# A change to a kernel

A Trainium2 kernel in Tile for eight cores. Each change is traced through the code before it is run; then its result is given, and at the end why.

## The inputs

From the reference program:

~~~python
kernel_name = 'mk_metaformer_d2_conv_nchw128_67af74'
~~~

The reference program's inputs, by name, type and shape, before any split over the cores:

~~~text
x: bfloat16 [4, 128, 128, 128]
L0_conv_w_off: bfloat16 [18, 128, 3, 3]
L0_conv_w_conv: bfloat16 [128, 128, 3, 3]
L0_ffn_router_w: bfloat16 [128, 8]
L0_ffn_router_b: bfloat16 [8]
L0_ffn_expert_w: bfloat16 [8, 128, 128]
L0_ffn_expert_b: bfloat16 [8, 128]
L1_conv_alphas: bfloat16 [128, 128]
L1_conv_betas: bfloat16 [128, 128]
L1_ffn_gate_w: bfloat16 [64, 128]
L1_ffn_gate_b: bfloat16 [64]
L1_ffn_weight1: bfloat16 [64, 129, 512]
L1_ffn_weight2: bfloat16 [64, 513, 128]
~~~

## The kernel

This version passes the check below. Parts that the changes do not touch are left out, as marked.

~~~python
import heapq
from contextlib import ExitStack
import concourse.bass as bass
import concourse.tile as tile
from concourse import mybir
from concourse.libnrt import ArmIdentity, get_dma_mask_from_physical
F32 = mybir.dt.float32
F16 = mybir.dt.float16
BF16 = mybir.dt.bfloat16
ALU = mybir.AluOpType
ACT = mybir.ActivationFunctionType
AX = mybir.AxisListType
I32 = mybir.dt.int32
U32 = mybir.dt.uint32
_STAGE = 4
_FAR = -16.0
NB = 9
NJ = 11
GW = 132
XW = 136
def input_shard_spec():
    ex = ("core_a", "core_b", "hbm")
    return {"L1_ffn_weight1": (ex, None, None), "L1_ffn_weight2": (ex, None, None)}
def kernel(tc, ins, outs):
    nc = tc.nc
    es = ExitStack()
    with es:
        _body(tc, nc, ins, outs, es)
def _affine_eq(nc, t, base, pattern, cm, fill):
    nc.gpsimd.affine_select(out=t, in_=t, compare_op=ALU.not_equal, fill=fill,
                            base=base, pattern=pattern, channel_multiplier=cm)
def _body(tc, nc, ins, outs, es):
    out = outs[0]
    x = ins["x"]
    pid = nc.partition_id()
    half = nc.snap(pid % 2) if hasattr(nc, "snap") else pid % 2
    img = nc.snap(pid // 2) if hasattr(nc, "snap") else pid // 2
    const = es.enter_context(tc.tile_pool(name="const", bufs=1))
    big = es.enter_context(tc.tile_pool(name="big", bufs=1))
    PSUM = bass.MemoryType.PSUM
    nc.scalar.preload_act_table_set("natural_log_exp_and_others")
    x1 = big.tile([128, 65 * 128], F16, name="x1", tag="A")
    ident = const.tile([128, 128], F16, name="ident")
    cmat = const.tile([128, 128], F16, name="cmat")
    ones = const.tile([128, 1], BF16, name="ones")
    epsc = const.tile([128, 2], F32, name="epsc")
    CE = const.tile([128, 8, 128], F16, name="CE")
    CR = const.tile([128, 8], F16, name="CR")
    rb8 = const.tile([128, 8], F32, name="rb8")
    EB = const.tile([128, 128], F16, name="EB")
    CA = const.tile([128, 128], F16, name="CA")
    GC = const.tile([128, 64], F16, name="GC")
    R = const.tile([128, 128], F16, name="R")
    wgt8 = const.tile([128, 8], F32, name="wgt8")
    identb = const.tile([128, 128], BF16, name="identb")
    gate_groups = [range(0, 4), range(4, 8), range(8, 12), range(12, 17)]
    rows_of = [(4 * c, 4) for c in range(16)] + [(64, 1)]
    dr = es.enter_context(tc.tile_pool(name="dr", bufs=1, space=bass.MemoryType.DRAM))
    gds = [dr.tile([n, 2, 8, 128], F16, name=f"gd{c}") for c, (l0, n) in enumerate(rows_of)]
    def gate_group(cs, pool, psum, dma=nc.sync):
        l0 = rows_of[cs[0]][0]
        T = sum(rows_of[c][1] for c in cs)
        st = {}
        def t3(name, n=8):
            return pool.tile([128, T, n], F32, name=name, tag=f"{name}_{T}")
        def qa(c):
            r0, n = rows_of[c]
            xc = psum()
            nc.tensor.matmul(xc[:, 0:128 * n], cmat[:], x1[:, r0 * 128:(r0 + n) * 128], start=True, stop=True)
            def later():
                sq = pool.tile([128, 512], BF16, name="gsq")
                nc.scalar.activation(out=sq[:, 0:128 * n], in_=xc[:, 0:128 * n], func=ACT.Square)
                st[c] = sq
            return later
        def qb(c):
            r0, n = rows_of[c]
            if "ls" not in st:
                st["ls"] = t3("ls", 9)
            sm = psum()
            smv = sm[:, 0:n * 9].rearrange("p (t k) -> p t k", k=9)
            for t in range(n):
                nc.tensor.matmul(smv[:, t, 0:1], st[c][:, 128 * t:128 * t + 128], ones[:], start=True, stop=True)
                nc.tensor.matmul(smv[:, t, 1:9], x1[:, (r0 + t) * 128:(r0 + t + 1) * 128], CR[:], start=True, stop=True)
            return lambda: nc.vector.tensor_copy(out=st["ls"][:, r0 - l0:r0 - l0 + n, :], in_=smv)
        def g2():
            rs = t3("rs", 1)
            nc.scalar.activation(out=rs[:], in_=st["ls"][:, :, 0:1], func=ACT.Ln, bias=epsc[:, 1:2])
            nc.scalar.activation(out=rs[:], in_=rs[:], func=ACT.Exp, scale=-0.5)
            st["rs"] = rs
        def g3():
            v = nc.vector
            wbc = wgt8[:].unsqueeze(1).to_broadcast([128, T, 8])
            bc = [128, T, 8]
            lo = t3("lo")
            v.tensor_tensor(out=lo[:], in0=st["ls"][:, :, 1:9], in1=st["rs"][:].to_broadcast(bc), op=ALU.mult)
            v.tensor_tensor(out=lo[:], in0=lo[:], in1=rb8[:].unsqueeze(1).to_broadcast(bc), op=ALU.add)
            m1 = t3("m1", 1)
            v.tensor_reduce(out=m1[:], in_=lo[:], axis=AX.X, op=ALU.max)
            lc = t3("lc")
            v.tensor_tensor(out=lc[:], in0=lo[:], in1=m1[:].to_broadcast(bc), op=ALU.subtract)
            oh, cur, mx = [], lc, None
            for r in range(2):
                eq = t3("eq")
                if r == 0:
                    v.scalar_tensor_tensor(out=eq[:], in0=cur[:], scalar=0.0, in1=wbc, op0=ALU.is_equal, op1=ALU.mult)
                else:
                    mx = t3("mx", 1)
                    v.tensor_reduce(out=mx[:], in_=cur[:], axis=AX.X, op=ALU.max)
                    v.tensor_tensor(out=eq[:], in0=cur[:], in1=mx[:].to_broadcast(bc), op=ALU.is_equal)
                    v.tensor_tensor(out=eq[:], in0=eq[:], in1=wbc, op=ALU.mult)
                wm = t3("wm", 1)
                v.tensor_reduce(out=wm[:], in_=eq[:], axis=AX.X, op=ALU.max)
                o = t3(f"oh{r}")
                v.tensor_tensor(out=o[:], in0=eq[:], in1=wm[:].to_broadcast(bc), op=ALU.is_equal)
                oh.append(o)
                if r == 0:
                    l2 = t3("lo")
                    v.scalar_tensor_tensor(out=l2[:], in0=o[:], scalar=-1e30, in1=lc[:], op0=ALU.mult, op1=ALU.add)
                    cur = l2
            st["oh"], st["mx"] = oh, mx
        def g4():
            e2 = t3("e2", 1)
            nc.scalar.activation(out=e2[:], in_=st["mx"][:], func=ACT.Exp)
            st["e2"] = e2
        def g5():
            e2, oh = st["e2"], st["oh"]
            den = t3("den", 1)
            nc.vector.tensor_scalar(out=den[:], in0=e2[:], scalar1=1.0, scalar2=None, op0=ALU.add)
            nc.vector.reciprocal(out=den[:], in_=den[:])
            bc = [128, T, 8]
            ga = t3("ga")
            v = nc.gpsimd
            v.tensor_tensor(out=ga[:], in0=oh[1][:], in1=e2[:].to_broadcast(bc), op=ALU.mult)
            v.tensor_tensor(out=ga[:], in0=ga[:], in1=oh[0][:], op=ALU.add)
            gc = pool.tile([128, T, 2, 8], F16, name="gc", tag=f"gc_{T}")
            v.tensor_tensor(out=ga[:], in0=ga[:], in1=den[:].to_broadcast(bc), op=ALU.mult)
            v.tensor_copy(out=gc[:, :, 1], in_=ga[:])
            v.tensor_tensor(out=gc[:, :, 0], in0=ga[:], in1=st["rs"][:].to_broadcast(bc), op=ALU.mult)
            st["gc"] = gc
        def g6(j):
            n = min(8, T - 8 * j)
            gtp = psum(F16)
            nc.tensor.transpose(gtp[0:16 * n, 0:128], st["gc"][:, 8 * j:8 * j + n].rearrange("p t a e -> p (t a e)"), ident[:])
            def later():
                gt = pool.tile([128, 128], F16, name="gt")
                nc.vector.tensor_copy(out=gt[0:16 * n, :], in_=gtp[0:16 * n, 0:128])
                for c in cs:
                    r0, m = rows_of[c]
                    o = r0 - l0 - 8 * j
                    if 0 <= o < n:
                        dma.dma_start(out=gds[c][:].rearrange("t a e w -> (t a e) w"), in_=gt[16 * o:16 * (o + m), :])
            return later
        return ([(lambda c=c: qa(c)) for c in cs], [(lambda c=c: qb(c)) for c in cs],
                [g2, g3, g4, g5] + [(lambda j=j: g6(j)) for j in range((T + 7) // 8)])
    order = [7, 8, 9, 6, 10, 5, 11, 4, 12, 3, 16, 13, 2, 14, 1, 15, 0]
    NPRE = 2
    pre = es.enter_context(tc.tile_pool(name="pre", bufs=1))
    gTs = [pre.tile([128, 512], F16, name=f"gT{i}") for i in range(4)]
    gbpre = [pre.tile([128, 4, 8, 128], F16, name=f"gbp{i}") for i in range(NPRE)]
    def gate_load(c, gb):
        n = rows_of[c][1]
        nc.sync.dma_start(out=gb[:, 0:n].rearrange("p t e w -> p t (e w)"),
                          in_=gds[c][:, 0].rearrange("t e w -> t (e w)").partition_broadcast(128))
        nc.sync.dma_start(out=gTs[order.index(c) % 4][0:8, 0:128 * n].rearrange("e (t w) -> e t w", w=128),
                          in_=gds[c][:, 1].rearrange("t e w -> e t w"))
    def prefetch():
        for i in range(NPRE):
            gate_load(order[i], gbpre[i])
    with ExitStack() as ph:
        xp = ph.enter_context(tc.tile_pool(name="xp", bufs=1))
        ph0 = ph
        ph = ph0.enter_context(ExitStack())
        wk = ph.enter_context(tc.tile_pool(name="wk", bufs=2))
        gp = ph.enter_context(tc.tile_pool(name="gp", bufs=3))
        ps_s = ph.enter_context(tc.tile_pool(name="ps_s", bufs=2, space=PSUM))
        ps_g = ph.enter_context(tc.tile_pool(name="ps_g", bufs=2, space=PSUM))
        ps_m = ph.enter_context(tc.tile_pool(name="ps_m", bufs=2, space=PSUM))
        xrs = [xp.tile([128, 40, 128], BF16, name=f"xr{s}") for s in range(2)]
        wo_raw = gp.tile([18, 128 * 9], BF16, name="wo_raw", tag="xpt")
        wc_raw = gp.tile([128, 128 * 9], BF16, name="wc_raw", tag="xpt")
        def xload(s, r0, n, src):
            nc.sync.dma_start(out=xrs[s][:, r0:r0 + n, :],
                              in_=x[bass.ds(img, 1), :, bass.ds(src, n), :].rearrange("o c r w -> (o c) r w"))
        xload(0, 0, 8, 93 - half * 64)
        nc.sync.dma_start(out=wo_raw[:], in_=ins["L0_conv_w_off"][:, :, :, :].rearrange("o c a b -> o (c a b)"))
        xload(0, 8, 27, 101 - half * 64)
        xload(0, 35, 5, half * 64)
        nc.sync.dma_start(out=wc_raw[:], in_=ins["L0_conv_w_conv"][:, :, :, :].rearrange("o c a b -> o (c a b)"))
        nc.vector.memset(ident[:], 0.0)
        _affine_eq(nc, ident[:], 0, [[-1, 128]], 1, 1.0)
        nc.vector.tensor_scalar(out=cmat[:], in0=ident[:], scalar1=-1.0 / 128, scalar2=None, op0=ALU.add)
        nc.vector.tensor_copy(out=identb[:], in_=ident[:])
        hsel = xp.tile([128, 2], F32, name="hsel")
        nc.vector.memset(hsel[:, 0:1], 0.0)
        nc.vector.memset(hsel[:, 1:2], 1.0)
        hflag = xp.tile([128, 1], F32, name="hflag")
        nc.sync.dma_start(out=hflag[:], in_=hsel[:, bass.ds(half, 1)])
        xload(1, 0, 3, 125 - half * 64)
        xload(1, 3, 37, half * 64)
        nc.vector.memset(ones[:], 1.0 / 128)
        nc.vector.memset(epsc[:, 0:1], 1e-6)
        nc.vector.memset(epsc[:, 1:2], 1e-5)
        woff = xp.tile([128, 9, 32], F16, name="woff")
        nc.vector.memset(woff[:], 0.0)
        xns, offs, ocs = [], [], []
        for s in range(2):
            xn = xp.tile([128, 40, XW], F16, name=f"xn{s}")
            nc.gpsimd.memset(xn[:, :, 0:3], 0.0)
            nc.gpsimd.memset(xn[:, :, 131:XW], 0.0)
            xns.append(xn)
            off = xp.tile([96, 33, GW], F16, name=f"off{s}")
            nc.gpsimd.memset(off[:, :, 128:GW], 0.0)
            offs.append(off)
            oc = xp.tile([96, 36, GW], F16, name=f"oc{s}")
            if s == 0:
                nc.vector.memset(oc[:, 0:12, :], 0.0)
            ocs.append(oc)
        c012 = xp.tile([1, 3, 4, GW], F16, name="c012")
        c0, c1, c2 = (c012[:, q] for q in range(3))
        nc.gpsimd.iota(c0, pattern=[[1, 4], [0, GW]], base=0, channel_multiplier=0,
                       allow_small_or_imprecise_dtypes=True)
        nc.gpsimd.iota(c1.rearrange("p r (j c) -> p r j c", c=12), pattern=[[0, 4], [0, 11], [1, 12]], base=0,
                       channel_multiplier=0, allow_small_or_imprecise_dtypes=True)
        nc.vector.memset(c2, 1.0)
        def center_consts(oc, b0, b1):
            for q, c in enumerate((c0, c1, c2)):
                nc.sync.dma_start(out=oc[9 + q:10 + q].rearrange("p (b r) w -> p b (r w)", r=4)[:, b0:b1],
                                  in_=c.rearrange("p r w -> p (r w)").unsqueeze(1).to_broadcast([1, b1 - b0, 4 * GW]))
        center_consts(ocs[0], 0, 3)
        for s, (a0, a1) in ((0, (35, 40)), (1, (0, 3))):
            nc.vector.tensor_scalar(out=xrs[s][:, a0:a1, :], in0=xrs[s][:, a0:a1, :],
                                    scalar1=hflag[:, 0:1], scalar2=None, op0=ALU.mult)
        wcv = xp.tile([128, 9, 128], F16, name="wcv")
        p2 = ps_m.tile([128, 9, 18], BF16, name="m_ps")
        for k in range(9):
            nc.tensor.transpose(p2[:, k, :], wo_raw[:, k::9], identb[0:18, 0:18])
        for d in range(2):
            nc.vector.tensor_copy(out=woff[:, :, 16 * d:16 * d + 9], in_=p2[:, :, d::2])
        def conv_weights():
            for k0 in (0, 5):
                n = 5 if k0 == 0 else 4
                p = ps_m.tile([128, 5, 128], BF16, name="m_ps")
                for k in range(n):
                    nc.tensor.transpose(p[:, k, :], wc_raw[:, k0 + k::9], identb[:])
                nc.vector.tensor_copy(out=wcv[:, k0:k0 + n, :], in_=p[:, 0:n, :])
        er = gp.tile([128, 8, 128], BF16, name="er", tag="G")
        rr = xp.tile([128, 8], BF16, name="rr")
        rbr = xp.tile([128, 8], BF16, name="rbr")
        ebr = xp.tile([8, 128], BF16, name="ebr")
        agr = gp.tile([128, 256], BF16, name="agr", tag="G")
        alr, gwr = agr[:, 0:128], agr[0:64, 128:256]
        def prep_loads():
            nc.sync.dma_start(out=er[:], in_=ins["L0_ffn_expert_w"][:, :, :].rearrange("e d c -> d e c"))
            nc.sync.dma_start(out=rr[:], in_=ins["L0_ffn_router_w"][:, :])
            nc.sync.dma_start(out=rbr[:], in_=ins["L0_ffn_router_b"][:].partition_broadcast(128))
            nc.sync.dma_start(out=ebr[:], in_=ins["L0_ffn_expert_b"][:, :])
            nc.sync.dma_start(out=alr, in_=ins["L1_conv_alphas"][:, :])
            nc.sync.dma_start(out=gwr, in_=ins["L1_ffn_gate_w"][:, :])
        def prep_weights():
            for hh in range(2):
                p = ps_m.tile([128, 4, 128], F32, name="m_ps")
                nc.tensor.matmul(p[:], cmat[:], er[:, 4 * hh:4 * hh + 4, :], start=True, stop=True)
                nc.vector.tensor_copy(out=CE[:, 4 * hh:4 * hh + 4, :], in_=p[:])
            p = ps_m.tile([128, 8], F32, name="m_ps")
            nc.tensor.matmul(p[:], cmat[:], rr[:], start=True, stop=True)
            nc.vector.tensor_copy(out=CR[:], in_=p[:])
            nc.vector.tensor_copy(out=rb8[:], in_=rbr[:])
            nc.gpsimd.memset(EB[:], 0.0)
            nc.vector.tensor_copy(out=EB[0:8, :], in_=ebr[:])
            for src, dst, m in ((alr, CA, 128), (gwr, GC, 64)):
                p = ps_m.tile([128, 128], F32, name="m_ps")
                nc.tensor.matmul(p[:, 0:m], src, identb[0:m, 0:m], start=True, stop=True)
                t_ = wk.tile([128, 128], F16, name="wtmp")
                nc.vector.tensor_copy(out=t_[:, 0:m], in_=p[:, 0:m])
                p = ps_m.tile([128, 128], F32, name="m_ps")
                nc.tensor.matmul(p[:, 0:m], cmat[:], t_[:, 0:m], start=True, stop=True)
                nc.vector.tensor_copy(out=dst[:], in_=p[:, 0:m])
            nc.gpsimd.memset(R[:], 0.0)
            _affine_eq(nc, R[:], -128, [[1, 128]], 1, 1.0)
            nc.gpsimd.memset(R[0:1, 0:1], 1.0)
            nc.gpsimd.iota(wgt8[:], pattern=[[-1, 8]], base=8, channel_multiplier=0,
                           allow_small_or_imprecise_dtypes=True)
        argw, sel = [], []
        for g, nt in ((0, 5), (1, 4)):
            full = xp.tile([96, (120, 114)[g]], F16, name=f"argw{g}")
            a = full[:, 0:24 * nt].rearrange("p (t j) -> p t j", j=24)
            v = xp.tile([96, nt, 24], F16, name=f"argv{g}")
# ... lines 288 to 304 left out
        amin = xp.tile([114, 528], F16, name="amin")
        nc.gpsimd.memset(amin[96:114, :], 0.0)
        for g, nt in ((0, 5), (1, 4)):
            s_ = xp.tile([24 * nt, nt, 128], F16, name=f"sel{g}")
# ... lines 309 to 315 left out
        def ln_units(i):
            s, b = bands[i]
            u = []
            for h in ((0, 1) if b == 0 else (b + 1,)):
                def ua(h=h):
                    xc = (ps_g.tile([128, 512], F32, name="g_ps") if i < 4 else ps_m.tile([128, 512], F32, name="m_ps"))
                    nc.tensor.matmul(xc[:], cmat[:], xrs[s][:, 4 * h:4 * h + 4, :], start=True, stop=True)
                    sq = wk.tile([128, 512], BF16, name="sq")
                    nc.scalar.activation(out=sq[:], in_=xc[:], func=ACT.Square)
                    lnst[s, h] = [sq, None]
                    def later():
                        xcs = wk.tile([128, 512], F16, name="xcs")
                        nc.vector.tensor_copy(out=xcs[:], in_=xc[:])
                        lnst[s, h][1] = xcs
                    return later
                def ub(h=h):
                    sq, xcs = lnst[s, h]
                    vp = ps_m.tile([128, 4], F32, name="m_ps")
                    for t in range(4):
                        nc.tensor.matmul(vp[:, t:t + 1], sq[:, 128 * t:128 * t + 128], ones[:], start=True, stop=True)
                    def later():
                        rs = wk.tile([128, 4], F32, name="rs")
                        nc.scalar.activation(out=rs[:], in_=vp[:], func=ACT.Ln, bias=epsc[:, 0:1])
                        r16 = wk.tile([128, 4], F16, name="r16")
                        nc.scalar.activation(out=r16[:], in_=rs[:], func=ACT.Exp, scale=-0.5)
                        lnst[s, h].append(r16)
                    return later
                def uc(h=h):
                    sq, xcs, r16 = lnst.pop((s, h))
                    rb = (ps_s.tile([128, 512], F32, name="s_ps") if i < 3 else ps_m.tile([128, 512], F32, name="m_ps"))
                    for t in range(4):
                        nc.tensor.matmul(rb[:, 128 * t:128 * t + 128], r16[:, t:t + 1].to_broadcast([128, 128]),
                                         ident[:], start=True, stop=True)
                    return lambda: nc.vector.tensor_tensor(
                        out=xns[s][:, 4 * h:4 * h + 4, 3:131], in0=rb[:].rearrange("p (r w) -> p r w", r=4),
                        in1=xcs[:].rearrange("p (r w) -> p r w", r=4), op=ALU.mult)
                u += [ua, ub, uc]
            return u
        def off_units(i):
# ... lines 355 to 359 left out
            def uo():
                op = ps_m.tile([96, 4, 128], F32, name="m_ps")
                for kx in range(3):
                    for ky in range(3):
                        nc.tensor.matmul(op[32 * ky:32 * ky + 32, 0:n, :], woff[:, 3 * ky + kx, :],
                                         xns[s][:, y + ky + 2:y + ky + 2 + n, kx + 2:kx + 130],
                                         start=(kx == 0), stop=(kx == 2))
                return lambda: nc.vector.tensor_copy(out=offs[s][:, y:y + n, 0:128], in_=op[:, 0:n, :])
            def us():
                for k in range(9):
                    ky, kx = k // 3, k % 3
                    o0, i0, w = (ky + y) * GW + kx, y * GW, n * GW - 4
                    eng = (nc.sync, nc.scalar, nc.gpsimd)[k % 3] if s == 0 and b < 1 else (nc.sync, nc.scalar)[k % 2] if s == 0 and b < 2 else nc.sync
                    eng.dma_start(out=ocs[s][:].rearrange("q r w -> q (r w)")[k:k + 81:16, o0:o0 + w],
                                  in_=offs[s][:].rearrange("q r w -> q (r w)")[k:k + 81:16, i0:i0 + w])
            return [uo, us]
        def band_rows(i):
            s, b = bands[i]
            return min(4, 34 + s - 4 * b)
        def pre_units(i):
# ... lines 380 to 382 left out
            def args(g):
                m = (120, 114)[g]
                L = wk.tile([120, 528], F16, name=f"L{g}")
                ap = ps_s.tile([128, 2, 512], F32, name="s_ps")
                for hh in range(nh):
                    nc.tensor.matmul(ap[0:m, hh, 0:264], argw[g][:],
                                     ocs[s][:, 4 * b + 2 * hh:4 * b + 2 * hh + 2, :], start=True, stop=True)
                t1 = wk.tile([120, 2, 264], F32, name="t1")
                nc.scalar.activation(out=t1[0:m, 0:nh], in_=ap[0:m, 0:nh, 0:264], func=ACT.Abs)
                (nc.vector if i < 2 else nc.gpsimd).tensor_scalar(out=t1[0:m, 0:nh], in0=t1[0:m, 0:nh], scalar1=1.0 - 2.0 ** -24, scalar2=0.0,
                                        op0=ALU.min, op1=ALU.max)
                lgs[i][g] = (L, t1)
            def logs(g):
                m = (120, 114)[g]
                L, t1 = lgs[i][g]
                nc.scalar.activation(out=L[0:m, :].rearrange("p (h w) -> p h w", h=2)[:, 0:nh], in_=t1[0:m, 0:nh],
                                     func=ACT.Ln, scale=-1.0, bias=1.0)
                lgs[i][g] = L
                if g == 1:
                    n = 264 * nh
                    nc.vector.tensor_tensor(out=amin[96:114, 0:n], in0=amin[96:114, 0:n], in1=L[96:114, 0:n], op=ALU.min)
            xw = wk.tile([128, NJ, 8, 16], F16, name="xw")
            xpt = gp.tile([128, NJ, 128], F16, name="xpt", tag="xpt")
            xpts[i] = xpt
            def win():
                base = xns[s][:, 4 * b:4 * b + 8, 0:16]
                src = bass.AP(tensor=base.tensor, offset=base.offset, ap=[list(base.ap[0]), [12, NJ], [XW, 8], [1, 16]])
                nc.gpsimd.tensor_copy(out=xw[:], in_=src)
            def tps(j0, j1):
                tp = ps_m.tile([128, 6, 128], F16, name="m_ps")
                for j in range(j0, j1):
                    nc.tensor.transpose(tp[:, j - j0, :], xw[:, j].rearrange("p a b -> p (a b)"), ident[:])
                return lambda: nc.vector.tensor_copy(out=xpt[:, j0:j1, :], in_=tp[:, 0:j1 - j0, :])
            return [lambda: args(0), win, lambda: args(1), lambda: tps(0, 6), lambda: tps(6, NJ), lambda: logs(0), lambda: logs(1)]
        def sel_unit(i, k):
            if k == 0:
                S_new = wk.tile([128, 9, 4, GW], F16, name="S", tag="S")
# ... lines 420 to 422 left out
            sp = ps_s.tile([128, 2, 512], F32, name="s_ps")
# ... lines 424 to 429 left out
        def smp_unit(i, j):
            if j == 0:
                G_new = gp.tile([128, 9, 4, GW], F16, name="G", tag="G")
                Gs[i] = G_new
            gq = ps_g.tile([128, 9, 4, 12], F32, name="g_ps")
            nr = band_rows(i)
            n = min(12, 130 - 12 * j)
            nc.tensor.matmul(gq[:, :, 0:nr, 0:n], xpts[i][:, j, :], Ss[i][:, :, 0:nr, 12 * j:12 * j + n], start=True, stop=True)
            if j in (5,):
                nc.scalar.copy(out=Gs[i][:, :, 0:nr, 12 * j:12 * j + n], in_=gq[:, :, 0:nr, 0:n])
            else:
                nc.vector.tensor_copy(out=Gs[i][:, :, 0:nr, 12 * j:12 * j + n], in_=gq[:, :, 0:nr, 0:n])
        def conv_unit(i, hb):
            s, b = bands[i]
# ... lines 444 to 447 left out
            def u():
                cp = ps_m.tile([128, 2, 128], F32, name="m_ps")
# ... lines 450 to 466 left out
        ET = mybir.EngineType
        ph.enter_context(tc.manual_schedule(engines={ET.Activation}))
        gw = ph.enter_context(tc.tile_pool(name="gw", bufs=1))
        def m_psum(dt=F32):
            return ps_m.tile([128, 512], dt, name="m_ps")
        seq = []
        def second_segment():
            z = xp.tile([128, 1], F16, name="z")
            nc.gpsimd.tensor_scalar(out=z[:], in0=wcv[:, 8, 0:1], scalar1=0.0, scalar2=0.0, op0=ALU.min, op1=ALU.max)
            zs.append(z)
        zs = []
        def zfill(t, n):
            nc.gpsimd.tensor_copy(out=t, in_=zs[0][0:t.shape[0], :].to_broadcast([t.shape[0], n]))
        def zrows(s, j):
            zfill(ocs[s][:, 4 * j:4 * j + 4, :].rearrange("p r w -> p (r w)"), 4 * GW)
            center_consts(ocs[s], j, j + 1)
# ... lines 483 to 488 left out
        for t in range(-4, nbands + 3):
# ... lines 490 to 494 left out
            if ok(t + 1):
                for q, f in zip((0.3, 0.32, 0.45, 0.55, 0.65, 0.8, 0.93), pre_units(t + 1)):
                    seq.append((t + q, 2, f))
            if ok(t - 3):
# ... lines 499 to 501 left out
            if ok(t + 2):
                seq += [(t + q, 4, f) for q, f in zip((0.1, 0.2), off_units(t + 2))]
            if ok(t + 4):
                l = ln_units(t + 4)
# ... lines 506 to 511 left out
        QA = 4.03
        for cs in gate_groups[:-1]:
            ua, ub, uc = gate_group(cs, gw, m_psum)
            for c, fa, fb_ in zip(cs, ua, ub):
                t = 9 * (c // 8) + c % 8 + QA
                seq += [(t, 7, fa), (t + 0.45, 7, fb_)]
            t += 0.95
            seq += [(t + d, 7, f) for d, f in zip((0.0, 0.15, 0.9, 1.0, 1.8, 1.9, 2.0), uc)]
        flag = xp.tile([1, 1], I32, name="flag")
        def far():
            am1 = xp.tile([114, 1], F16, name="am1")
            nc.vector.tensor_reduce(out=am1[96:114, :], in_=amin[96:114, :], axis=AX.X, op=ALU.min)
            fp = m_psum()
            nc.tensor.matmul(fp[0:1, 0:18], am1[96:114, :], ident[96:114, 96:114], start=True, stop=True)
            def later():
                fm = xp.tile([1, 1], F32, name="fm")
                nc.vector.tensor_reduce(out=fm[:], in_=fp[0:1, 0:18], axis=AX.X, op=ALU.min)
                nc.vector.tensor_scalar(out=flag[:], in0=fm[:], scalar1=_FAR, scalar2=None, op0=ALU.is_lt)
            return later
# ... lines 531 to 542 left out
                n_ += 1
        ph.close()
        fv = nc.values_load(flag[0:1, 0:1], min_val=0, max_val=1)
        with tc.If(fv > 0):
            _exact_conv(tc, nc, x, img, x1, xrs, xns, woff, wcv, hflag, cmat, ident, epsc, dr, gate_groups, gate_group)
            prefetch()
    if _STAGE == 1:
        _gather(tc, nc, x1[:, 0:8192], out)
        return
    p2 = es.enter_context(tc.tile_pool(name="big2", bufs=1))
    x2 = p2.tile([128, 65 * 128], F16, name="x2", tag="x2")
    x3 = p2.tile([128, 8192], F16, name="x3")
    P = p2.tile([128, 4096], F16, name="P")
    pst = ExitStack()
    ps = pst.enter_context(tc.tile_pool(name="ps", bufs=4, space=PSUM))
    ps1 = pst.enter_context(tc.tile_pool(name="ps1", bufs=1, space=PSUM))
    psa = pst.enter_context(tc.tile_pool(name="psa", bufs=2, space=PSUM))
    fst = ExitStack()
    fz = fst.enter_context(tc.tile_pool(name="fz", bufs=1))
    wk = fst.enter_context(tc.tile_pool(name="mwk", bufs=2))
    z3T = fz.tile([128, 64, 128], F16, name="z3T")
    L = fz.tile([128, 4096], F32, name="L")
    m8 = fz.tile([128, 8, 8], F32, name="m8")
    s8 = fz.tile([128, 8], F32, name="s8")
    def W(shape, dt=F32):
        return ps.tile(shape, dt, name="w")
    def rstd(src, n, eps):
        nt = n // 128
        xc = W([128, 512])
        nc.tensor.matmul(xc[:, 0:n], cmat[:], src, start=True, stop=True)
        sq = wk.tile([128, 512], BF16, name="sq")
        nc.scalar.activation(out=sq[:, 0:n], in_=xc[:, 0:n], func=ACT.Square)
        return sq
    def stat4(src, eps):
        sq = rstd(src, 512, eps)
        vp = ps1.tile([128, 4], F32, name="sm")
        for t in range(4):
            nc.tensor.matmul(vp[:, t:t + 1], sq[:, 128 * t:128 * t + 128], ones[:], start=True, stop=True)
        rs = wk.tile([128, 4], F32, name="rs4")
        nc.scalar.activation(out=rs[:], in_=vp[:], func=ACT.Ln, bias=epsc[:, eps:eps + 1])
        r16 = wk.tile([128, 4], F16, name="r16", bufs=8)
        nc.scalar.activation(out=r16[:], in_=rs[:], func=ACT.Exp, scale=-0.5)
        return r16
    ET = mybir.EngineType
    MAN = {ET.SP}
    gbs = dict(zip(order, gbpre))
    def moe_load(c):
        gbs[c] = fz3.tile([128, 4, 8, 128], F16, name="gb")
        gate_load(c, gbs[c])
    def moe_apply(c):
        gb, gT = gbs.pop(c), gTs[order.index(c) % 4]
        l0, nt = rows_of[c]
        n = 128 * nt
        c0 = l0 * 128
        acc = psa.tile([128, 512], F32, name="acc")
        nc.tensor.matmul(acc[:, 0:n], ident[:], x1[:, c0:c0 + n], start=True, stop=False)
        nc.tensor.matmul(acc[:, 0:n], EB[:], gT[:, 0:n], start=False, stop=False)
        for e0 in (0, 4):
            xg = wk.tile([128, 4, 512], F16, name="xg")
            nc.vector.tensor_tensor(
                out=xg[:, :, 0:n].rearrange("p e (t w) -> p e t w", w=128),
                in0=x1[:, c0:c0 + n].rearrange("p (t w) -> p t w", w=128).unsqueeze(1).to_broadcast([128, 4, nt, 128]),
                in1=gb[:, 0:nt, e0:e0 + 4, :].rearrange("p t e w -> p e t w"), op=ALU.mult)
            for e in range(4):
                nc.tensor.matmul(acc[:, 0:n], CE[:, e0 + e, :], xg[:, e, 0:n], start=False, stop=(e0 + e == 7))
        nc.scalar.copy(out=x2[:, c0:c0 + n], in_=acc[:, 0:n])
    def l1_chunk(q):
        src = x2[:, (61 - 4 * q) * 128:(65 - 4 * q) * 128]
        r16 = stat4(src, 0)
        Yp = W([128, 4, 128])
        for t in range(4):
            nc.tensor.matmul(Yp[:, t, :], src[:, 128 * t:128 * t + 128], CA[:], start=True, stop=True)
        Y = wk.tile([128, 4, 128], F16, name="Y", bufs=4)
        nc.vector.tensor_tensor(out=Y[:], in0=Yp[:], in1=r16[:].unsqueeze(2).to_broadcast([128, 4, 128]), op=ALU.mult)
        return Y
    def l1_combine(q, Y):
        op = psa.tile([128, 512], F32, name="acc")
        nc.tensor.matmul(op[:], ident[:], x2[:, 512 * q:512 * q + 512], start=True, stop=False)
        for i in range(4):
            nc.tensor.matmul(op[:, 128 * i:128 * i + 128], Y[:, 3 - i, :], R[:], start=False, stop=(i == 3))
        nc.scalar.copy(out=x3[:, 512 * q:512 * q + 512], in_=op[:])
    def ffn_pair(q):
        lp = ps1.tile([128, 512], F32, name="lp")
        cs = (q, 15 - q)
        r16s = [stat4(x3[:, 512 * c:512 * c + 512], 1) for c in cs]
        for h, c in enumerate(cs):
            nc.tensor.matmul(lp[64 * h:64 * h + 64, :], GC[:], x3[:, 512 * c:512 * c + 512], start=True, stop=True)
        return lambda: ffn_rest(q, cs, lp, r16s)
    def ffn_rest(q, cs, lp, r16s):
        rbp = W([128, 512])
        for t in range(4):
            for h in range(2):
                nc.tensor.matmul(rbp[64 * h:64 * h + 64, 128 * t:128 * t + 128],
                                 r16s[h][:, t:t + 1].to_broadcast([128, 64]), ident[:], start=True, stop=True)
        rb = wk.tile([128, 512], F16, name="rb")
        nc.scalar.copy(out=rb[:], in_=rbp[:])
        Lq = L[:, 512 * q:512 * q + 512]
        nc.vector.tensor_tensor(out=Lq, in0=lp[:], in1=rb[:], op=ALU.mult)
        nc.vector.max(out=m8[:, q, :], in_=Lq)
        nm = wk.tile([128, 1], F32, name="nm")
        nc.vector.tensor_scalar(out=nm[:], in0=m8[:, q, 0:1], scalar1=-1.0, scalar2=None, op0=ALU.mult)
        nc.scalar.activation(out=P[:, 512 * q:512 * q + 512], in_=Lq, func=ACT.Exp, bias=nm[:, 0:1], accum_out=s8[:, q:q + 1])
        for h, c in enumerate(cs):
            ct = W([128, 4, 128])
            for t in range(4):
                nc.tensor.matmul(ct[:, t, :], x3[:, 512 * c + 128 * t:512 * c + 128 * t + 128], cmat[:], start=True, stop=True)
            nc.vector.tensor_tensor(out=z3T[:, 32 * h + 4 * q:32 * h + 4 * q + 4, :], in0=ct[:],
                                    in1=r16s[h][:].unsqueeze(2).to_broadcast([128, 4, 128]), op=ALU.mult)
    w1 = fz.tile([128, 8, 512], BF16, name="w1")
    w2 = fz.tile([128, 8, 4, 128], BF16, name="w2")
    b1r = fz.tile([32, 128], BF16, name="b1r")
    b2r = fz.tile([8, 128], BF16, name="b2r")
    b1 = fz.tile([128, 32], F32, name="b1")
    b2 = fz.tile([128, 8], F32, name="b2")
    def load_ffn():
        nc.sync.dma_start(out=w1[:], in_=ins["L1_ffn_weight1"][:, 0:128, :].rearrange("e d h -> d e h"))
        for e in range(8):
            nc.sync.dma_start(out=w2[:, e], in_=ins["L1_ffn_weight2"][e, 0:512, :].rearrange("(m p) o -> p m o", p=128))
        for e in range(8):
            nc.sync.dma_start(out=b1r[4 * e:4 * e + 4, :], in_=ins["L1_ffn_weight1"][e, 128, :].rearrange("(m p) -> m p", p=128))
        nc.sync.dma_start(out=b2r[:], in_=ins["L1_ffn_weight2"][:, 512, :])
    def ffn_bias():
        for src, dst, m in ((b1r, b1, 32), (b2r, b2, 8)):
            p = W([128, 32])
            nc.tensor.matmul(p[:, 0:m], src[:], identb[0:m, 0:m], start=True, stop=True)
            nc.vector.tensor_copy(out=dst[:], in_=p[:, 0:m])
    done, l1s, l1d, ffs = set(), [], set(), []
    def ready_l1():
        return [q for q in range(16) if q not in l1s and {15 - q, 16 - q, q} <= done]
    with tc.manual_schedule(engines=MAN), tc.tile_pool(name="fz3", bufs=3) as fz3, tc.tile_pool(name="fzg", bufs=1) as fzg:
        ua, ub, uc = gate_group(gate_groups[-1], fzg, lambda dt=F32: W([128, 512], dt), nc.gpsimd)
        gq = [f for p in zip(ua, ub) for f in p] + uc
        for c in order[NPRE:3]:
            moe_load(c)
        GQ = 4
        combs, fas, fbs = [], [], []
        def comb(q, Y):
            l1_combine(q, Y)
            l1d.add(q)
            if 15 - q in l1d:
                fas.append(min(q, 15 - q))
        def flush(lst, f):
            todo, lst[:] = lst[:], []
            for a in todo:
                f(a)
        for i in range(len(order) + 3):
            if i + 3 < len(order):
                moe_load(order[i + 3])
            if i == len(order) - 3:
                load_ffn()
            if i < len(order):
                moe_apply(order[i])
                done.add(order[i])
            for f in gq[GQ * i:GQ * i + GQ]:
                r = f()
                if callable(r):
                    r()
            new = sorted(ready_l1(), key=lambda q: abs(q - 7.5))
            Ys = []
            for q in new:
                l1s.append(q)
                Ys.append((q, l1_chunk(q)))
            flush(combs, lambda a: comb(*a))
            combs += Ys
            flush(fbs, lambda f: f())
            flush(fas, lambda q: fbs.append(ffn_pair(q)))
        assert len(l1d) == 16 and not (combs or fas or fbs)
    if _STAGE == 2:
        fst.close(); _gather(tc, nc, x2[:, 0:8192], out); pst.close()
        return
    if _STAGE == 3:
        fst.close(); _gather(tc, nc, x3[:], out); pst.close()
        return
    pk = fz.tile([128, 9], F32, name="pk")
    nc.vector.max(out=pk[:, 0:8], in_=m8[:].rearrange("p a b -> p (a b)"))
    dq = fz.tile([128, 8], F32, name="dq")
    nc.vector.tensor_scalar(out=dq[:], in0=m8[:, :, 0], scalar1=pk[:, 0:1], scalar2=None, op0=ALU.subtract)
    nc.scalar.activation(out=dq[:], in_=dq[:], func=ACT.Exp)
    nc.vector.tensor_tensor(out=dq[:], in0=dq[:], in1=s8[:], op=ALU.mult)
    nc.vector.tensor_reduce(out=pk[:, 8:9], in_=dq[:], axis=AX.X, op=ALU.add)
    allp = fz.tile([128, 8, 9], F32, name="allp")
    with tc.collective(replica_groups=[list(range(8))], shared_outs=[allp[:]], sems=1) as cc:
        (recv,) = cc.sems
        cc.remote_dma_broadcast_einops(allp[:], pk[:], remote_sem=recv, repeat="R p f -> S p R f")
        cc.wait_inc(recv, 16, acquire=[allp[:]])
    perm = []
    for h in range(2):
        pm = fz.tile([128, 2, 64], F32, name=f"perm{h}")
        nc.gpsimd.memset(pm[:], 0.0)
        _affine_eq(nc, pm[:], -64 * h, [[0, 2], [-1, 64]], 1, 1.0)
        perm.append(pm)
    oeh = [p2.tile([128, 128], F16, name=f"oe{h}") for h in range(2)]
    for o in oeh:
        nc.gpsimd.memset(o[:], 0.0)
    mine = fz.tile([128, 2, 9], F32, name="mine")
    nc.vector.tensor_copy(out=mine[:], in_=allp[:, bass.ds(img * 2, 2), :])
    cp = W([128, 2, 18])
    for h in range(2):
        nc.tensor.matmul(cp[:, h, :], perm[h][:].rearrange("p a b -> p (a b)"),
                         mine[:].rearrange("p a b -> p (a b)"), start=True, stop=True)
    cand = fz.tile([128, 4, 9], F32, name="cand")
    nc.vector.tensor_copy(out=cand[:], in_=cp[:].rearrange("p h (g v) -> p (h g) v", v=9))
    t8 = fz.tile([128, 8], F32, name="t8")
    nc.vector.max(out=t8[:], in_=cand[:, :, 0:8])
    dm = fz.tile([128, 4], F32, name="dm")
    nc.vector.tensor_scalar(out=dm[:], in0=cand[:, :, 0], scalar1=t8[:, 0:1], scalar2=None, op0=ALU.subtract)
    nc.scalar.activation(out=dm[:], in_=dm[:], func=ACT.Exp)
    nc.vector.tensor_tensor(out=dm[:], in0=dm[:], in1=cand[:, :, 8], op=ALU.mult)
    Z = fz.tile([128, 1], F32, name="Z")
    nc.vector.tensor_reduce(out=Z[:], in_=dm[:], axis=AX.X, op=ALU.add)
    nc.scalar.activation(out=Z[:], in_=Z[:], func=ACT.Ln)
    nmz = fz.tile([128, 1], F32, name="nmz")
    nc.vector.scalar_tensor_tensor(out=nmz[:], in0=Z[:], scalar=-1.0, in1=t8[:, 0:1], op0=ALU.mult, op1=ALU.subtract)
    s8f = fz.tile([128, 8], F32, name="s8f")
    nc.scalar.activation(out=s8f[:], in_=m8[:, :, 0], func=ACT.Exp, bias=nmz[:, 0:1])
    dg = fz.tile([128, 8, 128], F16, name="dg")
    for q0, q1, eng in ((0, 2, nc.vector), (2, 8, nc.gpsimd)):
        eng.tensor_tensor(out=dg[:, q0:q1], in0=ident[:].unsqueeze(1).to_broadcast([128, q1 - q0, 128]),
                          in1=s8f[:, q0:q1].unsqueeze(2).to_broadcast([128, q1 - q0, 128]), op=ALU.mult)
    pool_s = fz.tile([128, 8, 8], F32, name="pool_s")
    pool_r = fz.tile([128, 8, 8], F32, name="pool_r")
    pp = psa.tile([128, 64], F32, name="acc")
    for q in range(8):
        sl = slice(512 * q, 512 * q + 512)
        nc.vector.scalar_tensor_tensor(out=P[:, sl], in0=L[:, sl], scalar=t8[:, 7:8], in1=P[:, sl],
                                       op0=ALU.is_ge, op1=ALU.mult)
        tp = W([128, 4, 128])
        for t in range(4):
            nc.tensor.matmul(tp[:, t, :], P[:, 512 * q + 128 * t:512 * q + 128 * t + 128], dg[:, q], start=True, stop=True)
        PT = wk.tile([128, 4, 128], F16, name="PT", bufs=4)
        if q in (4, 6):
            nc.vector.tensor_copy(out=PT[:], in_=tp[:])
        else:
            nc.scalar.copy(out=PT[:], in_=tp[:])
        for t in range(4):
            for h in range(2):
                nc.tensor.matmul(pp[:], z3T[:, 32 * h + 4 * q + t, :], PT[:, t, 64 * h:64 * h + 64],
                                 start=(q == 0 and t == 0 and h == 0), stop=(q == 7 and t == 3 and h == 1))
        if q < 5:
            nc.gpsimd.tensor_scalar(out=P[:, sl], in0=P[:, sl], scalar1=s8f[:, q:q + 1], scalar2=None, op0=ALU.mult)
    ffn_bias()
    gl = fz.tile([128, 1], F16, name="gl")
    nc.scalar.activation(out=gl[:], in_=s8f[:, 0:1], func=ACT.Gelu)
    nc.vector.tensor_copy(out=pool_s[:].rearrange("p a b -> p (a b)"), in_=pp[:])
    s8g = fz.tile([128, 8], F32, name="s8g")
    nc.vector.tensor_copy(out=s8g[:], in_=s8f[:])
    with tc.collective(replica_groups=[list(range(8))], shared_outs=[pool_r[:]], sems=1) as cc:
        (recv,) = cc.sems
        cc.remote_dma_broadcast_einops(pool_r[:], pool_s[:], remote_sem=recv, rearrange="R p S f -> S p R f")
        cc.wait_inc(recv, 16, acquire=[pool_r[:]])
    for q in range(5, 8):
        nc.scalar.mul(P[:, 512 * q:512 * q + 512], P[:, 512 * q:512 * q + 512], s8g[:, q:q + 1])
    pl = fz.tile([128, 8, 4], F16, name="pl")
    pv = pool_r[:].rearrange("p (b two) e -> p two e b", two=2)
    nc.vector.tensor_tensor(out=pl[:], in0=pv[:, 0], in1=pv[:, 1], op=ALU.add)
    hp = psa.tile([128, 32, 4], F32, name="acc")
    for e in range(8):
        for m in range(4):
            nc.tensor.matmul(hp[:, 4 * e + m, :], w1[:, e, 128 * m:128 * m + 128], pl[:, e, :], start=True, stop=True)
    hs = fz.tile([128, 32, 4], F32, name="hs")
    nc.vector.tensor_tensor(out=hs[:], in0=hp[:], in1=b1[:].unsqueeze(2).to_broadcast([128, 32, 4]), op=ALU.add)
    h16 = fz.tile([128, 32, 4], F16, name="h16")
    nc.scalar.activation(out=h16[:], in_=hs[:], func=ACT.Gelu)
    op2 = psa.tile([128, 8, 4], F32, name="acc")
    for e in range(8):
        for m in range(4):
            nc.tensor.matmul(op2[:, e, :], w2[:, e, m, :], h16[:, 4 * e + m, :], start=(m == 0), stop=(m == 3))
    o16 = fz.tile([128, 4, 8], F16, name="o16")
    nc.vector.tensor_tensor(out=o16[:].rearrange("p b e -> p e b"), in0=op2[:],
                            in1=b2[:].unsqueeze(2).to_broadcast([128, 8, 4]), op=ALU.add)
    oall = fz.tile([128, 8, 4, 8], F16, name="oall")
    with tc.collective(replica_groups=[list(range(8))], shared_outs=[oall[:]], sems=1) as cc:
        (recv,) = cc.sems
        cc.remote_dma_broadcast_einops(oall[:].rearrange("p r b e -> p r (b e)"), o16[:].rearrange("p b e -> p (b e)"),
                                       remote_sem=recv, repeat="R p f -> S p R f")
        cc.wait_inc(recv, 16, acquire=[oall[:]])
    omy = fz.tile([128, 2, 8, 8], F16, name="omy")
    osrc = oall[:, :, bass.ds(img, 1), :].rearrange("p r b e -> p (b r) e")
    for h in range(2):
        nc.vector.tensor_copy(out=omy[:, h], in_=osrc)
    otp = W([128, 128], F16)
    nc.tensor.transpose(otp[:], omy[:].rearrange("p h r e -> p (h r e)"), ident[:])
    for h in range(2):
        nc.vector.tensor_copy(out=oeh[h][64 * h:64 * h + 64, :], in_=otp[64 * h:64 * h + 64, :])
    fst.close()
    fb = p2.tile([128, 8192], BF16, name="fb", tag="x2")
    def update(c):
        h, q = (0, c) if c < 8 else (1, 15 - c)
        u = W([128, 512])
        if c % 2:
            nc.tensor.matmul(u[:], ident[:], x3[:, 512 * c:512 * c + 512], start=True, stop=False)
        nc.tensor.matmul(u[:], oeh[h][:], P[:, 512 * q:512 * q + 512], start=(c % 2 == 0), stop=True)
        if c % 2:
            nc.scalar.copy(out=fb[:, 512 * c:512 * c + 512], in_=u[:])
        else:
            nc.vector.tensor_tensor(out=fb[:, 512 * c:512 * c + 512], in0=u[:], in1=x3[:, 512 * c:512 * c + 512], op=ALU.add)
    for c in range(16):
        update(c)
    with tc.tile_pool(name="fin", bufs=1) as fin:
        _send(tc, nc, fin, fb, out)
    pst.close()
def _gather(tc, nc, src, out):
    with tc.tile_pool(name="fin", bufs=1) as fin:
        fb = fin.tile([128, 8192], BF16, name="fb")
        nc.vector.tensor_copy(out=fb[:], in_=src)
        _send(tc, nc, fin, fb, out)
def _exact_conv(tc, nc, x, img, x1, xrs, xns, woff, wcv, hflag, cmat, ident, epsc, dr, gate_groups, gate_group):
    PSUM = bass.MemoryType.PSUM
    zn = dr.tile([128 * 128, 128], F16, name="zn")
    with tc.tile_pool(name="sl", bufs=1) as sl, tc.tile_pool(name="slp", bufs=1, space=PSUM) as slp:
        kc = sl.tile([128, 2, 9], F32, name="kc")
# ... lines 854 to 857 left out
        row = sl.tile([128, 1], F32, name="row")
        with tc.For_i(0, 128, 1) as r:
            xl = sl.tile([128, 128], BF16, name="xl")
            nc.sync.dma_start(out=xl[:], in_=x[bass.ds(img, 1), :, bass.ds(r, 1), :].rearrange("o c r w -> (o c) (r w)"))
            ct = slp.tile([128, 128], F32, name="ct")
            nc.tensor.matmul(ct[:], xl[:], cmat[:], start=True, stop=True)
            sq = sl.tile([128, 128], F32, name="sq")
            va = sl.tile([128, 1], F32, name="va")
# ... lines 866 to 868 left out
            z = sl.tile([128, 128], F16, name="z")
# ... lines 870 to 872 left out
        def t(name, dt=F32):
            return sl.tile([128, 2, 9], dt, name=name)
        for s in range(2):
            v.tensor_scalar(out=row[:], in0=hflag[:], scalar1=(-64.0, 64.0)[s], scalar2=(96.0, 0.0)[s],
                            op0=ALU.mult, op1=ALU.add)
            with tc.For_i(0, 32 + s, 1) as i:
                op = slp.tile([128, 32], F32, name="op")
# ... lines 880 to 905 left out
                wc = sl.tile([128, 4, 9], F32, name="wc")
                ic = sl.tile([128, 4, 9], F32, name="ic")
                idx = sl.tile([128, 4, 9], U32, name="idx")
# ... lines 909 to 915 left out
                cp = slp.tile([128, 128], F32, name="cp")
                for k in range(9):
                    acc = sl.tile([128, 128], F32, name=f"acc{k % 2}")
                    for q in range(4):
                        g = sl.tile([128, 128], F16, name=f"g{(4 * k + q) % 8}")
# ... lines 921 to 928 left out
                    a16 = sl.tile([128, 128], F16, name="a16")
                    v.tensor_copy(out=a16[:], in_=acc[:])
                    tp = slp.tile([128, 128], F16, name="tp")
                    nc.tensor.transpose(tp[:], a16[:], ident[:])
                    at = sl.tile([128, 128], F16, name="at")
# ... lines 934 to 937 left out
        for cs in gate_groups[:-1]:
            ua, ub, uc = gate_group(cs, sl, lambda dt=F32: slp.tile([128, 512], dt, name="gps"))
            for f in [f for pr in zip(ua, ub) for f in pr] + uc:
                r_ = f()
                if callable(r_):
                    r_()
def _rank0_of(arm):
    full = int(arm)
    for k in range(full - full % 8, full - full % 8 + 8):
        a = ArmIdentity(k, n=512)
        if a.logical % 8 == 0:
            return a
    raise AssertionError(arm)
def _gather(tc, nc, src, out):
    with tc.tile_pool(name="fin", bufs=1) as fin:
        fb = fin.tile([128, 8192], BF16, name="fb")
        nc.vector.tensor_copy(out=fb[:], in_=src)
        _send(tc, nc, fin, fb, out)
def _send(tc, nc, fin, fb, out):
    cuts = list(range(0, 2048, 512)) + list(range(2048, 8193, 1024))
    NP = len(cuts) - 1
    ev = [fin.tile([128, 7, cuts[q + 1] - cuts[q]], BF16, name=f"ev{q}") for q in range(NP)]
    def store(q, r, ap):
        im, h = r // 2, r % 2
        row = ((96 if h == 0 else 32) + cuts[q] // 128) % 128
        n = (cuts[q + 1] - cuts[q]) // 128
        nc.sync.dma_start(out=out[im, :, row:row + n, :], in_=ap.rearrange("p (r w) -> p r w", w=128))
# ... lines 965 to 990 left out
~~~

## The check

Each version is built for the chip and then run in the instruction-level simulator with its race detector on. The run must end, and the outputs must be finite and agree with the reference within bounds. A version can fail by a data race, a semaphore race, a deadlock, NaN or inf, wrong values, a read of memory that it has not written, or a refusal by the build. The simulator fills memory that was never written with NaN and refuses most reads of bytes that still belong to an earlier tile. Tile gives a tile its slot at its first write; tiles of one tag take their slots in the order in which the code first writes them, while other ready work may be reordered; a deadlock over slots is found when the kernel is built.

## Change 1, to the kernel above

~~~diff
--- before.py
+++ after.py
@@ -152,7 +152,7 @@
             return later
         return ([(lambda c=c: qa(c)) for c in cs], [(lambda c=c: qb(c)) for c in cs],
                 [g2, g3, g4, g5] + [(lambda j=j: g6(j)) for j in range((T + 7) // 8)])
-    order = [7, 8, 9, 6, 10, 5, 11, 4, 12, 3, 16, 13, 2, 14, 1, 15, 0]
+    order = [7, 8, 9, 6, 10, 5, 11, 4, 3, 12, 2, 13, 16, 14, 1, 15, 0]
     NPRE = 2
     pre = es.enter_context(tc.tile_pool(name="pre", bufs=1))
     gTs = [pre.tile([128, 512], F16, name=f"gT{i}") for i in range(4)]
@@ -671,10 +671,10 @@
         return [q for q in range(16) if q not in l1s and {15 - q, 16 - q, q} <= done]
     with tc.manual_schedule(engines=MAN), tc.tile_pool(name="fz3", bufs=3) as fz3, tc.tile_pool(name="fzg", bufs=1) as fzg:
         ua, ub, uc = gate_group(gate_groups[-1], fzg, lambda dt=F32: W([128, 512], dt), nc.gpsimd)
-        gq = [f for p in zip(ua, ub) for f in p] + uc
+        gq = {0: [ua[0], ub[0], ua[1], ub[1]], 1: [ua[2], ub[2], ua[3], ub[3]], 2: [ua[4], ub[4]] + uc[0:2],
+              3: uc[2:3], 4: uc[3:4], 5: uc[4:]}
         for c in order[NPRE:3]:
             moe_load(c)
-        GQ = 4
         combs, fas, fbs = [], [], []
         def comb(q, Y):
             l1_combine(q, Y)
@@ -693,7 +693,7 @@
             if i < len(order):
                 moe_apply(order[i])
                 done.add(order[i])
-            for f in gq[GQ * i:GQ * i + GQ]:
+            for f in gq.get(i, []):
                 r = f()
                 if callable(r):
                     r()
~~~

### Trace

1. Hunks in order.
   - Hunk 1 permutes `order` from index 8 on. It touches the `gTs` index, the `gb` ring, when each `gds[c]` is read, and when `x2` chunks finish.
   - Hunk 2 turns `gq` from a list into a dict keyed by `i`, and drops `GQ`.
   - Hunk 3 changes the lookup to `gq.get(i, [])`.
   - No shape, pool or semaphore call changes.

2. Is the new `order` complete? It reads 7,8,9,6,10,5,11,4,3,12,2,13,16,14,1,15,0: seventeen distinct values covering 0 to 16. `prefetch` still takes 7 and 8, and the preloop load still takes 9.

3. Does the dict run every gate unit once and in order? `range(12, 17)` gives five `ua` and five `ub`. T is 17, so `g6` exists for j=0,1,2 and `uc` has seven entries.
   - i=0 and i=1 run chunks 12 to 15.
   - i=2 runs chunk 16, then `g2` and `g3`. i=3 runs `g4`, i=4 `g5`, i=5 the three `g6`.
   - The total is 4+4+4+1+1+3 = 17, the old sequence. `st["ls"]` is complete before `g2` reads it, and `oh`, `mx`, `e2`, `rs` and `gc` each precede their reader. In the single-buffer pool `fzg`, `gsq` is still read by `qb(c)` before the next `qa` rewrites it.

4. Is any `gds[c]` read before it is written? The old list finished at i=4; the new one finishes at i=5. The load at trip i is `moe_load(order[i + 3])`, ahead of that trip's gate units.
   - Chunk 12 has index 9 and loads at i=6. Chunk 13 (index 11) loads at i=8, 16 (12) at i=9, 14 (13) at i=10, and 15 (15) at i=12.
   - `g6(0)` writes 12 and 13, `g6(1)` writes 14 and 15, and `g6(2)` with n=1 writes 16, all at i=5. The closest case is one trip apart, write first in the code. The write is issued from `nc.gpsimd` and the read from `nc.sync`, two DMAs that the Trainium skill's DMA page says only a completion semaphore orders; both go through the tracked DRAM tile, so the read gets that wait.
   - Indices 8 and 10 are chunks 3 and 2, from earlier groups.

5. Can SP, scheduled by hand, block itself? At i=6 its load of 12 waits for the gpsimd DMA, whose chain is `x1`, PE, ACT, DVE and gpsimd work. None of that needs a later SP load. The `gb` ring has three slots: the load for index i+3 waits for `moe_apply` of index i, whose own load is already ahead on SP. No cycle forms.

6. Do the `gTs` indices still work? Index i+3 modulo 4 was last used by index i-1, whose apply was written one trip earlier. Chunk 16 moves to index 12, `gTs[0]`: it writes columns 0:128 and reads the same with n=128. Chunk 0, index 16, then reloads all 512 columns. `gb[:, 0:1]` likewise matches nt=1. Partitions 8 to 127 of `gTs` are zeroed in lines not printed, if anywhere; the mapping by index leaves them alone.

7. Do all L1 chunks become ready? A chunk q needs 15-q, 16-q and q done.
   - q8 at 1, q7 at 2, q9 at 3, q6 at 4, q10 at 5, q5 at 6, q11 at 7.
   - q4 and q12 at 9, q3 and q13 at 11, q2 at 13, q14 at 14, q1 at 15, q0 and q15 at 16.
   - `l1_chunk(q)` reads rows 61-4q to 64-4q, in chunks 15-q and 16-q, so the condition covers it.

8. Does the tail drain? Combines run a trip later, the last at i=17. Pairs are formed at 3, 5, 7, 10, 12, 14, 16 and 17. The last `ffn_rest` runs at i=18, and the loop ends at i=19, so the assert holds.

9. Can `lp`, with one slot, be taken by two pairs together? No trip forms two pairs, and `flush(fbs...)` precedes `flush(fas...)`. At 16 and 17 the rest of the first pair is written before the second pair's `lp`. `Y` has four slots against at most two new and two old; at i=16 it is two new plus one old. `r16` peaks well below its eight slots.

10. Do the values change? Each chunk's arithmetic and accumulation order is the same; only the chunk sequence moves.

11. Weighing: the riskiest access is the i=6 load of `gds[12]`, one trip after its write; it is closed by `5: uc[4:]` standing before `moe_load(order[9])`. Unprinted lines that might use `order` remain unknown. The forecast is a pass.

Verdict before the run: it passes the check (chance of passing: 93 in 100).

### Result

The version passed the check.

## Why change 1 passed

A near version produced NaN or inf:

~~~text
concourse.bass_interp.WorkerFailure: Worker process crashed during simulation: 1 (exit code 1), 2 (exit code 1), 3 (exit code 1), 4 (exit code 1), 5 (exit code 1), 6 (exit code 1), 7 (exit code 1), 8 (exit code 1)
Worker 1 raised bass_rust.NonfiniteError: gd12_168 has 524288 nan elements, 100%
(The other workers' errors are in this exception's `raised`, and on stderr.)
~~~

From that version to this one:

~~~diff
--- before.py
+++ after.py
@@ -153,5 +153,5 @@
         return ([(lambda c=c: qa(c)) for c in cs], [(lambda c=c: qb(c)) for c in cs],
                 [g2, g3, g4, g5] + [(lambda j=j: g6(j)) for j in range((T + 7) // 8)])
-    order = [7, 8, 9, 6, 10, 5, 11, 4, 12, 3, 16, 13, 2, 14, 1, 15, 0]
+    order = [7, 8, 9, 6, 10, 5, 11, 4, 3, 12, 2, 13, 16, 14, 1, 15, 0]
     NPRE = 2
     pre = es.enter_context(tc.tile_pool(name="pre", bufs=1))
@@ -673,5 +673,5 @@
         ua, ub, uc = gate_group(gate_groups[-1], fzg, lambda dt=F32: W([128, 512], dt), nc.gpsimd)
         gq = {0: [ua[0], ub[0], ua[1], ub[1]], 1: [ua[2], ub[2], ua[3], ub[3]], 2: [ua[4], ub[4]] + uc[0:2],
-              3: uc[2:3], 4: uc[3:4], 6: uc[4:]}
+              3: uc[2:3], 4: uc[3:4], 5: uc[4:]}
         for c in order[NPRE:3]:
             moe_load(c)
~~~

The easiest place to break is the read of `gds[12]`. Each trip runs `moe_load(order[i + 3])` before that trip's gate units. `g6(0)` writes `gds[12]` and `gds[13]`, and the other two `g6` units write 14, 15 and 16. All three now run at i=5 through `5: uc[4:]`. The new `order` puts 12 at index 9, so its load comes at i=6, after the write in the code. The dependency on the DRAM tile then makes the `nc.sync` load wait for the gpsimd DMA.

The near version had 12 at index 8 and `6: uc[4:]`: load at i=5, write at i=6. The load preceded any write, so there was nothing to wait for. Its message names `gd12_168` with 524288 NaN elements, which matches the broadcast read in `gate_load`: 128 × 4 × 8 × 128 = 524288.

Both differing lines are needed. The old order with `5:` would load at i=5 ahead of the gate units of that trip, and the new order with `6:` would load at i=6 ahead of them (both not run).

The deciding rule comes from the code and the message: a dependency follows the order in which accesses are written, so the write must stand before the read.

On a chip. No chip run of this version is shown, and a pass in the simulator leaves that open.

The trace in hindsight. Step 4 decided it: the `g6` units at i=5 against the load of chunk 12 at i=6, with the later loads at 8, 9, 10 and 12; step 3's count of 17 units supports it. Recounted, the readiness trips of step 7 and the eight pair trips of step 8 hold. In step 9, "at most two new and two old" is a safe bound; the true peak is three, at i=16. Step 6 left the zeroing of `gTs` partitions 8 to 127 to unprinted lines, and step 11 left open unprinted uses of `order`; the pass settles both for the simulator.

To carry over. When a processing order and the trips that produce its inputs are moved together, compare for each chunk the trip of its load with the trip of its write, and note which comes first inside a trip, since a load written before its producer gets no wait.
